# Gated token mixing, expert feed-forward layers and causal multi-head rotary attention

A Trainium2 kernel in raw Bass, and a series of changes to it. Each change is traced through the code, then its result is given.

The kernel runs its work as passes: `token_pass` for groups of 512 tokens, `moe_pass` for eight experts, and `row_max_pass` and `sequence_pass` for causal attention over sequences of 1024 tokens. In the passes `sp` moves data between DRAM and SBUF, `pe` multiplies and transposes into PSUM, and `act`, `pool` and `dve` evaluate activations, normalisation and sums. Each engine has its own instruction stream, and counting semaphores that are never lowered inside a pass order the streams; many waits use values computed from the loop index. `sequence_pass` overlaps three sequences: it loads and prepares `p`, attends over `b` and finishes and stores `q`, with three slots of `x` taken as `p % 3`. `row_max_pass`, `moe_pass` and the shifted form of `sequence_pass` run only if a flag is set.

## The inputs

The reference program's inputs, by name, type and shape:

~~~text
L0_attn_x: float32 [16, 1024, 256]
L0_attn_W_in: float32 [256, 512]
L0_attn_b_in: float32 [512]
L0_attn_basis_real: float32 [512, 8]
L0_attn_basis_imag: float32 [512, 8]
L0_attn_ln_w: float32 [16]
L0_attn_ln_b: float32 [16]
L0_attn_theta: float32 [8]
L0_attn_omega: float32 [8]
L0_attn_sigma: float32 [8]
L0_attn_W_sp: float32 [8, 512]
L0_attn_b_sp: float32 [512]
L0_attn_W_g: float32 [512, 512]
L0_attn_b_g: float32 [512]
L0_attn_W_out: float32 [512, 256]
L0_attn_b_out: float32 [256]
L0_attn_norm_w: float32 [256]
L0_attn_norm_b: float32 [256]
L0_ffn_gate_w: float32 [8, 256]
L0_ffn_w1: float32 [8, 256, 256]
L0_ffn_b1: float32 [8, 256]
L0_ffn_w2: float32 [8, 256, 256]
L0_ffn_b2: float32 [8, 256]
L1_attn_Wq: float32 [256, 256]
L1_attn_Wk: float32 [256, 256]
L1_attn_Wv: float32 [256, 256]
L1_attn_Wo: float32 [256, 256]
L1_ffn_base_w: float32 [256, 256]
L1_ffn_base_b: float32 [256]
L1_ffn_gate_w: float32 [10, 256]
L1_ffn_lora_A: float32 [8, 16, 256]
L1_ffn_lora_B: float32 [8, 256, 16]
~~~

## The kernel

This version passes the check below. Parts that the changes do not touch are left out, as marked.

~~~python
from contextlib import ExitStack, contextmanager
import concourse.bass as bass
from concourse import mybir
F32 = mybir.dt.float32
BF16 = mybir.dt.bfloat16
U32 = mybir.dt.uint32
I32 = mybir.dt.int32
ACT = mybir.ActivationFunctionType
ALU = mybir.AluOpType
AX = mybir.AxisListType
P = 128
D = 256
DC = D // P
S = 1024
TS = S // P
DIN = 512
FC = DIN // P
E0 = 8
E1 = 10
NT = 8
RANK = 16
NZ = NT * RANK
NZG = NZ + E1
H = 16
HD = 16
HG = 4
NHG = H // HG
QC = 512
NQC = S // QC
KQ = QC // P
GT = 4
GTOK = GT * P
EPS = 1e-5
MASKED = -1e30
D_LIMIT = 1e30
INV_D_LIMIT = 1e25
SLOTS = 6
QPARTS = [0, 0, 0, 1, 1, 2]
KPARTS = [0, 1, 2, 0, 1, 0]
ROWS = SLOTS * HD
RUNS = (((0, 0, 1), (1, 0, 1), (2, 0, 2), (4, 1, 2)), ((0, 0, 3), (3, 0, 2), (5, 0, 1)))
VW = HD + 1
STEPS = NHG * sum(KQ * (qc + 1) for qc in range(NQC))
def at(buf, k):
    if isinstance(k, int):
        return buf[:, k]
    return buf[:, bass.ds(k, 1)].squeeze(1)
def row_bcast(ap, n, shape):
    return ap.unsqueeze(1).to_broadcast(shape)
class Pools:
    def __init__(self, nc, ctx, prefix):
        self.nc, self.ctx, self.prefix, self.sems = nc, ctx, prefix, []
    def sb(self, name, shape, dt=F32):
        return self.ctx.enter_context(self.nc.sbuf_tensor(self.prefix + name, shape, dt))
    def ps(self, name, shape, dt=F32):
        return self.ctx.enter_context(self.nc.psum_tensor(self.prefix + name, shape, dt))
    def sem(self, name):
        self.sems.append(self.nc.alloc_semaphore(self.prefix + name))
        return self.sems[-1]
# ... lines 60 to 64 left out
def only_if(eng, flag):
    if flag is None:
        yield
    else:
        value = eng.value_load(flag, min_val=0, max_val=1)
        with eng.If(value == 1):
            yield
        with eng.Else():
            eng.nop()
        eng.nop()
def norm_stats(dve, rows, stats, moments):
    for t in range(GT):
        dve.bn_stats(stats[:, t, :], rows(t))
    dve.drain()
    for t in range(GT):
        last = dve.bn_aggr(moments[:, t, :], stats[:, t, :])
    return last
# ... lines 82 to 85 left out
def norm_apply(dve, out, rows, moments, rstd):
    for t in range(GT):
        last = dve.tensor_scalar(out[:, t, :], rows(t), moments[:, t, 0:1], rstd[:, t:t + 1], ALU.subtract, ALU.mult)
    return last
def token_pass(nc, io, const, stage, mix, src, fallback, dst):
    n_groups = io["tokens"] // GTOK
    pre = f"t{stage}_"
    with ExitStack() as ctx:
# ... lines 94 to 117 left out
        if mix:
# ... lines 119 to 137 left out
            moments3_ready, rstd3_ready = m.sem("moments3_ready"), m.sem("rstd3_ready")
            xn3_ready, turned3, xn3T_ready = m.sem("xn3_ready"), m.sem("turned3"), m.sem("xn3T_ready")
            stored, slot_waited = m.sem("stored"), m.sem("slot_waited")
        rT, rT_ready = (xn3T, xn3T_ready) if mix else (xnT, xnT_ready)
        src_g, dst_g, fb_g = (None if a is None else a.rearrange("(g t p) d -> g p t d", t=GT, p=P)
                              for a in (src, dst, fallback))
        def dram_at(v, g):
            return v[g] if isinstance(g, int) else v[bass.ds(g, 1)].squeeze(0)
        ctx.callback(m.free_sems)
        block = ctx.enter_context(nc.Block())
        @block.sync
        def _(sp):
            def load_from(v):
                def load(g):
                    sp.dma_start(at(x, g % 4), dram_at(v, g)).then_inc(loaded, 16)
                return load
            def run(load):
                def slot_done(g):
                    if mix:
                        sp.wait_ge(x_new, g + 1)
                        sp.dma_start(dram_at(dst_g, g), at(x, g % 4)).then_inc(stored, 16)
                        sp.wait_ge(stored, g * 16 + 16)
                        sp.sem_inc(slot_waited, 1)
                    else:
                        sp.wait_ge(xn_ready, g + 1)
                load(0)
                sp.wait_ge(loaded, 16)
                load(1)
                with sp.Fori(0, n_groups - 2) as g:
                    slot_done(g)
                    sp.wait_ge(loaded, g * 16 + 32)
                    load(g + 2)
                slot_done(n_groups - 2)
                slot_done(n_groups - 1)
            sp.dma_start(gate[:], io["gate0T"].rearrange("(c p) e -> p c e", p=P)).then_inc(weights, 16)
            if mix:
                for buf, name in ((w_inT, "w_inT"), (w_g, "w_g"), (w_out, "w_out")):
                    sp.dma_start(buf[:], io[name].rearrange("(c p) e -> p c e", p=P)).then_inc(weights, 16)
                for buf, name in ((b_in, "b_in"), (b_g, "b_g"), (b_sp, "b_sp"), (b_out, "b_out"),
                                  (norm_w, "norm_w"), (norm_b, "norm_b")):
                    sp.dma_start(buf[:], io[name]).then_inc(weights, 16)
            if fallback is None:
                run(load_from(src_g))
            else:
                kept = sp.value_load(const["flag"][0:1, stage - 1:stage], min_val=0, max_val=1)
                with sp.If(kept == 1):
                    run(load_from(fb_g))
                with sp.Else():
                    run(load_from(src_g))
                sp.nop()
            if mix:
                sp.wait_ge(stored, 16 * n_groups)
        n_weights = 16 * (10 if mix else 1)
        @block.tensor
        def _(pe):
# ... lines 193 to 216 left out
            def log_turn(g):
                pe.wait_ge(logT_copied, g + 1)
                pe.wait_ge(group_done, g + 1)
                pe.sem_inc(log_waited, 1)
                for t in range(GT):
                    last = pe.transpose(ps_log[:, t * E0:(t + 1) * E0], logT[:, t * P:(t + 1) * P],
# ... lines 223 to 248 left out
            else:
# ... lines 250 to 252 left out
                with pe.Fori(1, n_groups) as g:
                    turn(xn, g, xn_ready, turned)
                    mix_gate(g)
                    mix_out(g)
                    turn(xn3, g - 1, xn3_ready, turned3)
                    log_parts(g - 1)
                    log_turn(g - 1)
                turn(xn3, n_groups - 1, xn3_ready, turned3)
                log_parts(n_groups - 1)
                log_turn(n_groups - 1)
# ... lines 263 to 265 left out
        def _(act):
            if mix:
                act.wait_ge(folded_pe, 1)
                for c in range(DC):
                    act.activation(w_ig[:, c, :], psG[c][:], ACT.Copy).then_inc(folded, 1)
            def copy_turned(g, done_sem, out, out_ready):
                for c in range(DC):
                    act.wait_ge(done_sem, g * DC + c + 1)
                    act.activation(out[:, c, :], psT[c][:], ACT.Copy).then_inc(out_ready, 1)
            def copy_logT(g):
                act.wait_ge(logT_ready, g + 1)
                act.activation(logT[:], ps_logT[0:E0, :], ACT.Copy).then_inc(logT_copied, 1)
            def silus(g):
                for f in range(FC):
                    act.wait_ge(gate_ready, g * FC + f + 1)
                    act.activation(silu[:, f, :], psG[f % 2][:], ACT.Silu, bias=b_ig[:, f:f + 1]).then_inc(gate_silu, 1)
            if not mix:
                with act.Fori(0, n_groups) as g:
                    copy_turned(g, turned, xnT, xnT_ready)
                    copy_logT(g)
            else:
                act.sem_inc(gate_silu, 2)
                act.wait_ge(folded, 4)
                copy_turned(0, turned, xnT, xnT_ready)
                silus(0)
                with act.Fori(1, n_groups) as g:
                    copy_turned(g, turned, xnT, xnT_ready)
                    silus(g)
                    copy_turned(g - 1, turned3, xn3T, xn3T_ready)
                    copy_logT(g - 1)
                copy_turned(n_groups - 1, turned3, xn3T, xn3T_ready)
                copy_logT(n_groups - 1)
        @block.gpsimd
        def _(pool):
            def rstd_of(g, ready, mom, ve, rs, done_sem):
                pool.wait_ge(ready, g + 1)
                norm_rstd(pool, mom, ve[:], rs[:], const["eps"][:], const["minus_half"][:]).then_inc(done_sem, 1)
            def shifted(g):
                pool.wait_ge(xn_ready, g + 1)
                pool.tensor_tensor(at(xn_b, g % 2), xn[:], row_bcast(b_out[:], GT, [P, GT, D]), ALU.add)
                pool.tensor_tensor(at(x_b, g % 2), at(x, g % 4), row_bcast(norm_b[:], GT, [P, GT, D]),
                                   ALU.add).then_inc(shifted_ready, 1)
            if not mix:
                with pool.Fori(0, n_groups) as g:
                    rstd_of(g, moments_ready, moments, var_eps, rstd, rstd_ready)
            else:
                pool.wait_ge(weights, n_weights)
                rstd_of(0, moments_ready, moments, var_eps, rstd, rstd_ready)
                shifted(0)
                with pool.Fori(1, n_groups) as g:
                    rstd_of(g, moments_ready, moments, var_eps, rstd, rstd_ready)
                    shifted(g)
                    rstd_of(g - 1, moments2_ready, moments2, var_eps2, rstd2, rstd2_ready)
                    rstd_of(g - 1, moments3_ready, moments3, var_eps3, rstd3, rstd3_ready)
                rstd_of(n_groups - 1, moments2_ready, moments2, var_eps2, rstd2, rstd2_ready)
                rstd_of(n_groups - 1, moments3_ready, moments3, var_eps3, rstd3, rstd3_ready)
        @block.vector
        def _(dve):
            if mix:
# ... lines 325 to 329 left out
                dve.tensor_tensor(b_ig[:], ps_log[:, 0:FC], b_g[:], ALU.add).then_inc(folded, 1)
                dve.sem_inc(r_ready, 2)
            dve.memset(tally[:], 0.0)
            dve.sem_inc(group_done, 1)
            def normalise(g):
                dve.wait_ge(loaded, g * 16 + 16)
                rows = lambda t: at(x, g % 4)[:, t, :]
                norm_stats(dve, rows, stats, moments).then_inc(moments_ready, 1)
                dve.wait_ge(rstd_ready, g + 1)
                if not isinstance(g, int) or g > 0:
                    dve.wait_ge(turned, g * DC)
                    if mix:
                        dve.wait_ge(shifted_ready, g)
                norm_apply(dve, xn, rows, moments, rstd).then_inc(xn_ready, 1)
            def mix_sums(g):
                dve.wait_ge(shifted_ready, g + 1)
                for u in range(GT // 2):
                    dve.wait_ge(mixed, g * 2 + u + 1)
                    dve.tensor_tensor(r[:, 2 * u:2 * u + 2, :], psY[u][:], at(xn_b, g % 2)[:, 2 * u:2 * u + 2, :],
                                      ALU.add).then_inc(r_ready, 1)
                dve.drain()
                norm_stats(dve, lambda t: r[:, t, :], stats2, moments2).then_inc(moments2_ready, 1)
                dve.wait_ge(rstd2_ready, g + 1)
                for t in range(GT):
                    dve.tensor_scalar(r[:, t, :], r[:, t, :], moments2[:, t, 0:1], rstd2[:, t:t + 1],
                                      ALU.subtract, ALU.mult)
                dve.drain()
                dve.tensor_tensor(r[:], r[:], row_bcast(norm_w[:], GT, [P, GT, D]), ALU.mult)
                dve.drain()
                dve.tensor_tensor(at(x, g % 4), r[:], at(x_b, g % 2), ALU.add).then_inc(x_new, 1)
                dve.drain()
                rows = lambda t: at(x, g % 4)[:, t, :]
                norm_stats(dve, rows, stats3, moments3).then_inc(moments3_ready, 1)
                dve.wait_ge(rstd3_ready, g + 1)
                if not isinstance(g, int) or g > 0:
                    dve.wait_ge(turned3, g * DC)
                norm_apply(dve, xn3, rows, moments3, rstd3).then_inc(xn3_ready, 1)
            def route(g):
                dve.wait_ge(log_ready, g + 1)
                dve.tensor_copy(logits[:], ps_log[:, 0:GT * E0]).then_inc(group_done, 1)
                dve.drain()
                for t in range(GT):
                    dve.max(best[:, t, :], logits[:, t, :])
                dve.drain()
                for t in range(GT):
                    dve.max_index(best_at[:, t, :], best[:, t, :], logits[:, t, :])
                dve.drain()
                for k, chosen in ((0, chosen0), (1, chosen1)):
                    dve.tensor_tensor(chosen[:], const["iota0"][:], best_at[:, :, k:k + 1].to_broadcast([P, GT, E0]),
                                      ALU.is_equal)
                dve.drain()
                dve.tensor_tensor(tally[:], tally[:], chosen0[:], ALU.add)
                dve.drain()
                dve.tensor_tensor(tally[:], tally[:], chosen1[:], ALU.add)
# ... lines 384 to 406 left out
def moe_pass(nc, io, const, stage, src, dst):
    n_groups = io["tokens"] // GTOK
    with ExitStack() as ctx:
# ... lines 410 to 430 left out
        hidden_made, silu_made = m.sem("hidden_made"), m.sem("silu_made")
        y_made, y_taken, x_new = m.sem("y_made"), m.sem("y_taken"), m.sem("x_new")
        src_g, dst_g = (a.rearrange("(g t p) d -> g p t d", t=GT, p=P) for a in (src, dst))
        flag = const["flag"][0:1, stage:stage + 1]
# ... lines 435 to 437 left out
        def _(sp):
            with only_if(sp, flag):
                sp.dma_start(gate[:], io["gate0T"].rearrange("(c p) e -> p c e", p=P)).then_inc(weights, 16)
                sp.dma_start(w1[:], io["w1T"].rearrange("e (c p) f -> p e c f", p=P)).then_inc(weights, 16)
                sp.dma_start(w2[:], io["w2T"].rearrange("e (c p) f -> p e c f", p=P)).then_inc(weights, 16)
                sp.dma_start(b1[:], io["b1"]).then_inc(weights, 16)
                sp.dma_start(b2[:], io["b2"]).then_inc(weights, 16)
                with sp.Fori(0, n_groups) as g:
                    sp.dma_start(x[:], src_g[bass.ds(g, 1)].squeeze(0)).then_inc(loaded, 16)
                    sp.wait_ge(x_new, g + 1)
                    sp.dma_start(dst_g[bass.ds(g, 1)].squeeze(0), x[:]).then_inc(stored, 16)
                    sp.wait_ge(stored, g * 16 + 16)
                    sp.sem_inc(slot_waited, 1)
        @block.tensor
        def _(pe):
            with only_if(pe, flag):
                pe.wait_ge(weights, 80)
                with pe.Fori(0, n_groups) as g:
                    pe.wait_ge(xn_ready, g + 1)
                    for c in range(DC):
                        for t in range(GT):
                            last = pe.transpose(psT[c][:, t * P:(t + 1) * P], xn[:, t, c * P:(c + 1) * P],
                                                const["ident"][:])
                        last.then_inc(turned, 1)
                    pe.wait_ge(xnT_ready, g * DC + DC)
                    for t in range(GT):
                        for c in range(DC):
                            last = pe.matmul(ps_log[:, t * E0:(t + 1) * E0], xnT[:, c, t * P:(t + 1) * P],
                                             gate[:, c, :], start=(c == 0), stop=(c == DC - 1))
                    last.then_inc(log_ready, 1)
                    for e in range(E0):
                        n = g * (E0 * 2) + e * 2
                        for f in range(DC):
                            pe.wait_ge(silu_made, n + f + 1)
                            for c in range(DC):
                                last = pe.matmul(psH[f][:], w1[:, e, c, f * P:(f + 1) * P], xnT[:, c, :],
                                                 start=(c == 0), stop=(c == DC - 1))
                            last.then_inc(hidden_made, 1)
                        pe.wait_ge(silu_made, n + 4)
                        for u in range(2):
                            pe.wait_ge(y_taken, n + u + 1)
                            for t in range(2):
                                tok = slice((2 * u + t) * P, (2 * u + t + 1) * P)
                                for f in range(DC):
                                    last = pe.matmul(psY[u][:, t, :], hidden[:, f, tok], w2[:, e, f, :],
                                                     start=(f == 0), stop=(f == DC - 1))
                            last.then_inc(y_made, 1)
        @block.scalar
        def _(act):
            with only_if(act, flag):
                act.sem_inc(silu_made, 2)
                act.wait_ge(weights, 80)
                with act.Fori(0, n_groups) as g:
                    for c in range(DC):
                        act.wait_ge(turned, g * DC + c + 1)
                        act.activation(xnT[:, c, :], psT[c][:], ACT.Copy).then_inc(xnT_ready, 1)
                    act.wait_ge(gap_ready, g + 1)
                    act.activation(share[:], share[:], ACT.Exp).then_inc(exp_ready, 1)
                    for e in range(E0):
                        n = g * (E0 * 2) + e * 2
                        act.wait_ge(y_made, n)
                        for f in range(DC):
                            act.wait_ge(hidden_made, n + f + 1)
                            act.activation(hidden[:, f, :], psH[f][:], ACT.Silu, bias=b1[:, e, f:f + 1])\
                               .then_inc(silu_made, 1)
        @block.gpsimd
        def _(pool):
            with only_if(pool, flag):
                with pool.Fori(0, n_groups) as g:
                    pool.wait_ge(moments_ready, g + 1)
                    norm_rstd(pool, moments, var_eps[:], rstd[:], const["eps"][:],
                              const["minus_half"][:]).then_inc(rstd_ready, 1)
        @block.vector
        def _(dve):
            with only_if(dve, flag):
                dve.sem_inc(y_taken, 2)
                dve.wait_ge(weights, 80)
                with dve.Fori(0, n_groups) as g:
                    rows = lambda t: x[:, t, :]
# ... lines 517 to 549 left out
                    for e in range(E0):
                        for u in range(2):
                            dve.wait_ge(y_made, g * (E0 * 2) + e * 2 + u + 1)
                            dve.tensor_tensor(y[:], psY[u][:], row_bcast(b2[:, e, :], 2, [P, 2, D]), ALU.add)\
                               .then_inc(y_taken, 1)
                            dve.drain()
                            for t in range(2):
# ... lines 557 to 563 left out
TAIL = STEPS
PREP = {
# ... lines 566 to 576 left out
POST = {
# ... lines 578 to 583 left out
BANKED = {"turn", "zg", "zturn", "y", "qk", "v", "wo", "denom"}
SLOT_OF, SLOT_END = [], []
for _hg in range(NHG):
    for _qc in range(NQC):
        SLOT_OF += [(_hg, _qc, _kb) for _kb in range(KQ * (_qc + 1))]
        SLOT_END.append(len(SLOT_OF) - 1)
NSLOTS = len(SLOT_END)
HGSTEPS = STEPS // NHG
COPY_AT = {min(e + 1, TAIL): n for n, e in enumerate(SLOT_END)}
DENOM_AT = {min(e + 2, TAIL): n for n, e in enumerate(SLOT_END)}
def banked(table):
    return sum(kind in BANKED for items in table.values() for kind, _ in items)
N_PREP, N_POST = banked(PREP), banked(POST)
class Uses:
    def __init__(self):
        self.base, self.k = 0, 0
    def next(self):
        self.k += 1
        return self.base + self.k
    def so_far(self):
        return self.base + self.k
# ... lines 605 to 607 left out
    def leave(self, turns, per_turn):
        self.base, self.k = self.start + turns * per_turn, 0
def row_max_pass(nc, io, const):
    NB = io["tokens"] // S
    with ExitStack() as ctx:
# ... lines 613 to 616 left out
        rest, part = m.sb("rest", [HG * TS, P]), m.sb("part", [HG * TS, 3, P], BF16)
        s_tile = [m.ps(f"s_tile{k}", [P, S]) for k in range(2)]
        turned = m.ps("turned", [P, QC])
        rows_loaded, part_stored, tabled = m.sem("rows_loaded"), m.sem("part_stored"), m.sem("tabled")
        scored, maxed, max_ready = m.sem("scored"), m.sem("maxed"), m.sem("max_ready")
        max_turned, part_ready, waited = m.sem("max_turned"), m.sem("part_ready"), m.sem("waited")
        parts_r = io["parts"].rearrange("b a c e (i g j) t -> b g a (c e i) (j t)", g=NHG, j=HG)
        shift_w = io["shift"].rearrange("b c (g j) (u p) -> b g (j u) c p", j=HG, p=P)
        flag = const["flag"][0:1, 2:3]
        NSC = HG * TS
        ctx.callback(m.free_sems)
        block = ctx.enter_context(nc.Block())
        @block.sync
        def _(sp):
            with only_if(sp, flag):
                with sp.Fori(0, NB) as b:
                    for hg in range(NHG):
                        src = parts_r[bass.ds(b, 1)].squeeze(0)[hg]
                        sp.wait_ge(maxed, (b * NHG + hg) * NSC)
                        for a, buf in ((0, q_rows), (1, k_rows)):
                            for slot, c, n in RUNS[a]:
                                sp.dma_start(buf[slot * HD:(slot + n) * HD].rearrange("r h t -> r (h t)"),
                                             src[a, c * HD:(c + n) * HD]).then_inc(rows_loaded, 16)
                        sp.wait_ge(part_ready, b * NHG + hg + 1)
                        for c in range(3):
                            sp.dma_start(shift_w[bass.ds(b, 1)].squeeze(0)[hg, :, c], part[:, c, :])\
                              .then_inc(part_stored, 16)
                        sp.wait_ge(part_stored, (b * NHG + hg) * 48 + 48)
                        sp.sem_inc(waited, 1)
        @block.gpsimd
        def _(pool):
            with only_if(pool, flag):
                pool.memset(identb[:], 0.0)
                pool.memset(mask[:], 0.0)
                pool.drain()
                pool.affine_select(out=identb[:], in_=identb[:], compare_op=ALU.not_equal, fill=1.0,
                                   base=0, pattern=[[-1, P]], channel_multiplier=1)
                pool.affine_select(out=mask[:], in_=mask[:], compare_op=ALU.is_ge, fill=MASKED,
                                   base=0, pattern=[[-1, P]], channel_multiplier=1)
                pool.drain()
                pool.sem_inc(tabled, 1)
        @block.tensor
        def _(pe):
            with only_if(pe, flag):
                pe.wait_ge(tabled, 1)
                with pe.Fori(0, NB) as b:
                    for hg in range(NHG):
                        base = (b * NHG + hg) * NSC
                        pe.wait_ge(rows_loaded, (b * NHG + hg) * 112 + 112)
                        for n in range(NSC):
                            h, qt = n // TS, n % TS
                            tile = s_tile[n % 2]
                            if n >= 2:
                                pe.wait_ge(maxed, base + n - 1)
                            for k0 in range(0, (qt + 1) * P, QC):
                                k1 = min(k0 + QC, (qt + 1) * P)
                                pe.matmul(tile[:, k0:k1], q_rows[:, h, qt * P:(qt + 1) * P], k_rows[:, h, k0:k1],
                                          start=True, stop=True)
                            pe.matmul(tile[:, qt * P:(qt + 1) * P], identb[:], mask[:], start=False, stop=True,
                                      skip_group_check=True).then_inc(scored, 1)
                        pe.wait_ge(max_ready, b * NHG + hg + 1)
                        pe.transpose(turned[0:NSC, 0:P], row_max[:], const["ident"][:]).then_inc(max_turned, 1)
        @block.vector
        def _(dve):
            with only_if(dve, flag):
                with dve.Fori(0, NB) as b:
                    for hg in range(NHG):
                        base = (b * NHG + hg) * NSC
                        for n in range(NSC):
                            qt = n % TS
                            dve.wait_ge(scored, base + n + 1)
                            dve.tensor_reduce(row_max[:, n:n + 1], s_tile[n % 2][:, 0:(qt + 1) * P], AX.X, ALU.max)\
                               .then_inc(maxed, 1)
                        dve.drain()
                        dve.sem_inc(max_ready, 1)
                        dve.wait_ge(max_turned, b * NHG + hg + 1)
                        dve.wait_ge(part_stored, (b * NHG + hg) * 48)
                        dve.tensor_scalar(row_maxT[:], turned[0:NSC, 0:P], -1.0, None, ALU.mult)
                        dve.drain()
                        dve.tensor_copy(part[:, 0, :], row_maxT[:])
                        dve.drain()
                        dve.tensor_tensor(rest[:], row_maxT[:], part[:, 0, :], ALU.subtract)
                        dve.drain()
                        dve.tensor_copy(part[:, 1, :], rest[:])
                        dve.drain()
                        dve.tensor_tensor(part[:, 2, :], rest[:], part[:, 1, :], ALU.subtract).then_inc(part_ready, 1)
def sequence_pass(nc, io, const, shifted):
    NB = io["tokens"] // S
    n_rows = ROWS + (3 if shifted else 0)
    per_rows = 16 * (8 if shifted else 7)
    flag = const["flag"][0:1, 2:3] if shifted else None
    with ExitStack() as ctx:
        m = Pools(nc, ctx, "r_" if shifted else "s_")
        x = m.sb("x", [P, 3, TS, D])
        w_ag, w_base, w_b = m.sb("w_ag", [P, DC, NZG]), m.sb("w_base", [P, DC, D]), m.sb("w_b", [P, D])
        half_b = m.sb("half_b", [P, D])
        w_qk = m.sb("w_qk", [P, 2, DC, D])
        w_v, w_o = m.sb("w_v", [P, DC, D]), m.sb("w_o", [P, NHG, D])
        cos, sin = m.sb("cos", [P, S]), m.sb("sin", [P, S])
        identb, mask = m.sb("identb", [P, P], BF16), m.sb("mask", [P, P], BF16)
# ... lines 717 to 721 left out
        sums, recip = m.sb("sums", [P, 2, QC]), m.sb("recip", [P, QC])
        attn = m.sb("attn", [P, NHG, S])
        rope = m.sb("rope", [P, 4, QC])
        turned_qk, rest = m.sb("turned_qk", [P, 2, QC]), m.sb("rest", [P, 2, QC])
# ... lines 726 to 748 left out
        weights, tabled, halved = m.sem("weights"), m.sem("tabled"), m.sem("halved")
        x_loaded, x_stored = m.sem("x_loaded"), m.sem("x_stored")
        scored = [m.sem(f"scored{p}") for p in range(2)]
        exped = [m.sem(f"exped{p}") for p in range(2)]
        used, copied = m.sem("used"), m.sem("copied")
        checked, rotated, attn_ready = m.sem("checked"), m.sem("rotated"), m.sem("attn_ready")
        part_ready = [m.sem(f"part_ready{c}") for c in range(3)]
        part_stored = [m.sem(f"part_stored{c}") for c in range(3)]
        rest_ready = m.sem("rest_ready")
        rows_loaded = [m.sem(f"rows_loaded{k}") for k in range(2)]
# ... lines 759 to 765 left out
        def dram_at(vw, b):
            return vw[b] if isinstance(b, int) else vw[bass.ds(b, 1)].squeeze(0)
        def sequences(eng, iteration, uses_a, uses_b):
            iteration(None, 0, None)
            iteration(0, 1, None)
            with eng.Fori(1, NB - 1) as b:
                uses_a.enter(b - 1, N_PREP)
                uses_b.enter(b - 1, N_POST + NSLOTS)
                iteration(b, b + 1, b - 1)
            uses_a.leave(NB - 2, N_PREP)
            uses_b.leave(NB - 2, N_POST + NSLOTS)
            iteration(NB - 1, None, NB - 2)
            iteration(None, None, NB - 1)
        ctx.callback(m.free_sems)
        block = ctx.enter_context(nc.Block())
        @block.sync
        def _(sp):
            with only_if(sp, flag):
                bank_b = Uses()
                for buf, name in ((w_ag, "w_agT"), (w_base, "w_baseT"), (w_v, "w_vT")):
                    sp.dma_start(buf[:], io[name].rearrange("(c p) e -> p c e", p=P)).then_inc(weights, 16)
                sp.dma_start(w_qk[:, 0], io["w_qT"].rearrange("(c p) e -> p c e", p=P)).then_inc(weights, 16)
                sp.dma_start(w_qk[:, 1], io["w_kT"].rearrange("(c p) e -> p c e", p=P)).then_inc(weights, 16)
                for buf, name in ((w_b, "w_b"), (half_b, "base_b"), (cos, "cos"), (sin, "sin")):
                    sp.dma_start(buf[:], io[name]).then_inc(weights, 16)
                sp.wait_ge(tabled, 1)
                for hg in range(NHG):
                    for j in range(HG):
                        h = hg * HG + j
                        sp.dma_start(w_o[32 * j:32 * j + HD, hg, :],
                                     io["w_oT"][h * HD:(h + 1) * HD, :]).then_inc(weights, 16)
                def rows(b, hg):
                    k = hg % 2
                    if not (isinstance(b, int) and b == 0 and hg < 2):
                        sp.wait_ge(used, b * STEPS + HGSTEPS * (hg - 1) + 2)
                    span = slice(hg * HG * S, (hg + 1) * HG * S)
                    for a, buf in ((0, q_rows), (1, k_rows)):
                        for slot, c, n in RUNS[a]:
                            sp.dma_start(buf[slot * HD:(slot + n) * HD, k, :, :].rearrange("r h t -> r (h t)"),
                                         dram_at(parts_r, b)[a, c * HD:(c + n) * HD, span]).then_inc(rows_loaded[k], 16)
                    if shifted:
                        sp.dma_start(q_rows[ROWS:n_rows, k], dram_at(io["shift"], b)[:, hg * HG:(hg + 1) * HG, :])\
                          .then_inc(rows_loaded[k], 16)
                def store_part(b, j, c):
                    a, g = j % 2, j // 2
                    sp.wait_ge(part_ready[c], b * 4 + j + 1)
                    sp.dma_start(dram_at(parts_w, b)[a, c, :, :, g * QC:(g + 1) * QC], part[c][:]).then_inc(part_stored[c], 16)
                def iteration(b, p, q):
                    for s in range(STEPS + 1):
                        if s == 0 and p is not None:
                            if not isinstance(p, int) or p >= 3:
                                sp.wait_ge(x_stored, (p - 2) * 16)
                            sp.dma_start(at(x, p % 3), dram_at(x_in, p)).then_inc(x_loaded, 16)
                        if b is not None and s in (HGSTEPS, 2 * HGSTEPS):
                            rows(b, s // HGSTEPS + 1)
                        if p is not None:
                            for kind, j in PREP.get(s, ()):
                                if kind == "high":
                                    store_part(p, j, 0)
                                if kind == "mid":
                                    store_part(p, j, 1)
                                if kind == "low":
                                    store_part(p, j, 2)
                                    if j == 3:
                                        for c in range(3):
                                            sp.wait_ge(part_stored[c], p * 64 + 64)
                                        rows(p, 0)
                        if q is not None:
                            for kind, _ in POST.get(s, ()):
                                if kind in BANKED:
                                    bank_b.next()
                                if kind == "store":
                                    sp.wait_ge(post.free, bank_b.so_far() + 1)
                                    sp.dma_start(dram_at(x_out, q), at(x, q % 3)).then_inc(x_stored, 16)
                        if b is not None and s in DENOM_AT:
                            bank_b.next()
                    if p is not None:
                        rows(p, 1)
                sequences(sp, iteration, Uses(), bank_b)
                sp.wait_ge(x_stored, 16 * NB)
        @block.tensor
        def _(pe):
            with only_if(pe, flag):
                bank_a, bank_b = Uses(), Uses()
                def fill(side, uses):
                    n = uses.next()
                    pe.wait_ge(side.free, n)
                def side_item(side, uses, kind, k, b):
                    if kind in BANKED:
                        fill(side, uses)
                    if kind == "turn":
                        g, c = k // 2, k % 2
                        pe.wait_ge(side.xn_ready, b * side.norms + g + 1)
                        for t in range(GT):
                            last = pe.transpose(side.bank[:, t * P:(t + 1) * P], side.xn[:, t, c * P:(c + 1) * P],
                                                const["ident"][:])
                        last.then_inc(side.full, 1)
                    if kind == "zg":
# ... lines 864 to 898 left out
                    if kind == "wo":
                        pe.wait_ge(attn_ready, b * NSLOTS + NSLOTS)
                        for t in range(2):
                            for hg in range(NHG):
                                last = pe.matmul(side.bank[:, t * D:(t + 1) * D],
                                                 attn[:, hg, (2 * k + t) * P:(2 * k + t + 1) * P], w_o[:, hg, :],
                                                 start=(hg == 0), stop=(hg == NHG - 1))
                        last.then_inc(side.full, 1)
                def score(b, s):
# ... lines 908 to 961 left out
                if shifted:
                    pe.wait_ge(ones_ready, 1)
                pe.sem_inc(used, 2)
                sequences(pe, iteration, bank_a, bank_b)
                if not shifted:
                    pe.wait_ge(copied, NB * NSLOTS + 2)
                    pe.wait_ge(seen_ready, 1)
                    for c in range(2):
# ... lines 970 to 975 left out
        def _(act):
            with only_if(act, flag):
                bank_a, bank_b = Uses(), Uses()
                def side_item(side, uses, kind, k, b):
# ... lines 980 to 992 left out
                    if kind == "high":
                        act.wait_ge(rotated, b * 4 + k + 1)
                        if not isinstance(b, int) or b * 4 + k > 0:
                            act.wait_ge(part_stored[0], (b * 4 + k) * 16)
                        act.activation(part[0][:], turned_qk[:], ACT.Copy).then_inc(part_ready[0], 1)
                    if kind == "mid":
                        act.wait_ge(rest_ready, b * 4 + k + 1)
                        if not isinstance(b, int) or b * 4 + k > 0:
                            act.wait_ge(part_stored[1], (b * 4 + k) * 16)
                        act.activation(part[1][:], rest[:], ACT.Copy).then_inc(part_ready[1], 1)
                def exps(b, s):
# ... lines 1004 to 1026 left out
                for p in range(2):
                    act.sem_inc(exped[p], 1)
                sequences(act, iteration, bank_a, bank_b)
        @block.gpsimd
        def _(pool):
            with only_if(pool, flag):
                bank_a, bank_b = Uses(), Uses()
                def side_item(side, uses, kind, k, b):
# ... lines 1035 to 1044 left out
                    if kind == "high":
                        pool.wait_ge(side.free, uses.so_far() + 1)
                        if not isinstance(b, int) or b * 4 + k > 0:
                            pool.wait_ge(part_ready[0], b * 4 + k)
                        pool.tensor_tensor(turned_qk[:, 0, :], rope[:, 0, :], rope[:, 2, :], ALU.subtract)
                        pool.tensor_tensor(turned_qk[:, 1, :], rope[:, 1, :], rope[:, 3, :], ALU.add).then_inc(rotated, 1)
                    if kind == "mid":
                        pool.wait_ge(part_ready[0], b * 4 + k + 1)
                        if not isinstance(b, int) or b * 4 + k > 0:
                            pool.wait_ge(part_ready[1], b * 4 + k)
                        pool.tensor_tensor(rest[:], turned_qk[:], part[0][:], ALU.subtract).then_inc(rest_ready, 1)
                    if kind == "low":
                        pool.wait_ge(part_ready[1], b * 4 + k + 1)
                        if not isinstance(b, int) or b * 4 + k > 0:
                            pool.wait_ge(part_stored[2], (b * 4 + k) * 16)
                        pool.tensor_tensor(part[2][:], rest[:], part[1][:], ALU.subtract).then_inc(part_ready[2], 1)
                def iteration(b, p, q):
# ... lines 1062 to 1089 left out
                pool.drain()
                pool.sem_inc(tabled, 1)
                sequences(pool, iteration, bank_a, bank_b)
                pool.drain()
                pool.sem_inc(seen_ready, 1)
        @block.vector
        def _(dve):
            with only_if(dve, flag):
                bank_a, bank_b = Uses(), Uses()
                def side_item(side, uses, kind, k, b):
# ... lines 1100 to 1108 left out
                    if kind == "norm":
                        g = k % 2
                        dve.wait_ge(side.rstd_ready, b * side.norms + k + 1)
                        before = uses.so_far()
                        if not isinstance(before, int) or before > 0:
                            dve.wait_ge(side.full, before)
                        rows = lambda t: at(x, b % 3)[:, GT * g + t, :]
# ... lines 1116 to 1164 left out
                    if kind == "qk":
                        j, eo = k // 2, k % 2
                        g = j // 2
                        dve.wait_ge(side.full, n)
                        if not isinstance(b, int) or b * 4 + j > 0:
                            dve.wait_ge(rotated, b * 4 + j)
                        tok = slice(g * QC, (g + 1) * QC)
# ... lines 1172 to 1181 left out
                def copy_sums(b, n):
                    dve.wait_ge(used, b * STEPS + SLOT_END[n] + 3)
                    if not isinstance(b, int) or b * NSLOTS + n >= 2:
                        dve.wait_ge(checked, b * NSLOTS + n - 1)
                    dve.tensor_copy(sums[:, n % 2, :], o_bank[n % 2][:]).then_inc(copied, 1)
                def divide(b, n):
                    k = bank_b.next()
                    dve.wait_ge(post.full, k)
                    if not isinstance(b, int) or b * NSLOTS + n > 0:
                        dve.wait_ge(checked, b * NSLOTS + n)
                    dve.reciprocal(recip[:], post.bank[:]).then_inc(post.free, 1)
# ... lines 1193 to 1212 left out
                dve.drain()
                dve.sem_inc(halved, 1)
                dve.sem_inc(prep.free, 1)
                dve.sem_inc(post.free, 1)
# ... lines 1217 to 1245 left out
            def _(pool):
                pool.memset(const["ident"][:], 0.0)
                pool.memset(const["ones"][:], 1.0)
                pool.memset(const["eps"][:], EPS)
                pool.memset(const["minus_half"][:], -0.5)
                pool.drain()
                pool.affine_select(out=const["ident"][:], in_=const["ident"][:], compare_op=ALU.not_equal, fill=1.0,
                                   base=0, pattern=[[-1, P]], channel_multiplier=1)
                pool.iota(const["iota0"][:], pattern=[[0, GT], [1, E0]], base=0, channel_multiplier=0,
                          allow_small_or_imprecise_dtypes=True).then_inc(built, 1)
                pool.wait_ge(built, 1)
# ... lines 1257 to 1266 left out
    def rows(a):
        return c(np.broadcast_to(a, (P, a.shape[-1])))
    def column(a):
        return c(a.reshape(-1, P).T)
    def pairs(w):
        return c(w.reshape(H, HD // 2, 2, D).transpose(2, 1, 0, 3).reshape(D, D).T)
# ... lines 1273 to 1291 left out
def kernel(**inputs):
# ... lines 1293 to 1300 left out
    io = {name: nc.dram_tensor(name, a.shape, mybir.dt.from_np(a.dtype), kind="ExternalInput").ap()
# ... lines 1302 to 1304 left out
    for name in ("x_moe", "x_mix"):
        io[name] = nc.dram_tensor(name, (tokens, D), F32).ap()
    io["parts"] = nc.dram_tensor("parts", (shape[0], 2, 3, 2, P, S), BF16).ap()
    io["shift"] = nc.dram_tensor("shift", (shape[0], 3, H, S), BF16).ap()
    io["out"] = nc.dram_tensor("out", (tokens, D), F32, kind="ExternalOutput").ap()
# ... lines 1310 to 1313 left out
~~~

## The check

Each version is built for the chip and then run in the instruction-level simulator with its race detector on. The run must end, and the outputs must be finite and agree with the reference within bounds. A version can fail by a data race (a PSUM bank conflict among them), a semaphore race, a deadlock, NaN or inf, wrong values, a read of memory that it has not written, or a refusal by the build. The simulator fills memory that was never written with NaN and refuses most reads of bytes that still belong to an earlier tile.

## Change 1, to the kernel above

This one passes the check and is taken as given; a later change starts from it.

~~~diff
--- before.py
+++ after.py
@@ -361,8 +361,6 @@
                 rows = lambda t: at(x, g % 4)[:, t, :]
                 norm_stats(dve, rows, stats3, moments3).then_inc(moments3_ready, 1)
                 dve.wait_ge(rstd3_ready, g + 1)
-                if not isinstance(g, int) or g > 0:
-                    dve.wait_ge(turned3, g * DC)
                 norm_apply(dve, xn3, rows, moments3, rstd3).then_inc(xn3_ready, 1)
             def route(g):
                 dve.wait_ge(log_ready, g + 1)
@@ -495,7 +493,7 @@
                     act.activation(share[:], share[:], ACT.Exp).then_inc(exp_ready, 1)
                     for e in range(E0):
                         n = g * (E0 * 2) + e * 2
-                        act.wait_ge(y_made, n)
+                        act.wait_ge(y_taken, n + 2)
                         for f in range(DC):
                             act.wait_ge(hidden_made, n + f + 1)
                             act.activation(hidden[:, f, :], psH[f][:], ACT.Silu, bias=b1[:, e, f:f + 1])\
@@ -632,7 +630,6 @@
                 with sp.Fori(0, NB) as b:
                     for hg in range(NHG):
                         src = parts_r[bass.ds(b, 1)].squeeze(0)[hg]
-                        sp.wait_ge(maxed, (b * NHG + hg) * NSC)
                         for a, buf in ((0, q_rows), (1, k_rows)):
                             for slot, c, n in RUNS[a]:
                                 sp.dma_start(buf[slot * HD:(slot + n) * HD].rearrange("r h t -> r (h t)"),
@@ -690,7 +687,6 @@
                         dve.drain()
                         dve.sem_inc(max_ready, 1)
                         dve.wait_ge(max_turned, b * NHG + hg + 1)
-                        dve.wait_ge(part_stored, (b * NHG + hg) * 48)
                         dve.tensor_scalar(row_maxT[:], turned[0:NSC, 0:P], -1.0, None, ALU.mult)
                         dve.drain()
                         dve.tensor_copy(part[:, 0, :], row_maxT[:])
@@ -782,6 +778,7 @@
         def _(sp):
             with only_if(sp, flag):
                 bank_b = Uses()
+                sp.sem_inc(x_stored, 16)
                 for buf, name in ((w_ag, "w_agT"), (w_base, "w_baseT"), (w_v, "w_vT")):
                     sp.dma_start(buf[:], io[name].rearrange("(c p) e -> p c e", p=P)).then_inc(weights, 16)
                 sp.dma_start(w_qk[:, 0], io["w_qT"].rearrange("(c p) e -> p c e", p=P)).then_inc(weights, 16)
@@ -814,7 +811,7 @@
                     for s in range(STEPS + 1):
                         if s == 0 and p is not None:
                             if not isinstance(p, int) or p >= 3:
-                                sp.wait_ge(x_stored, (p - 2) * 16)
+                                sp.wait_ge(x_stored, (p - 1) * 16)
                             sp.dma_start(at(x, p % 3), dram_at(x_in, p)).then_inc(x_loaded, 16)
                         if b is not None and s in (HGSTEPS, 2 * HGSTEPS):
                             rows(b, s // HGSTEPS + 1)
@@ -842,7 +839,7 @@
                     if p is not None:
                         rows(p, 1)
                 sequences(sp, iteration, Uses(), bank_b)
-                sp.wait_ge(x_stored, 16 * NB)
+                sp.wait_ge(x_stored, 16 * NB + 16)
         @block.tensor
         def _(pe):
             with only_if(pe, flag):
~~~

## Change 2, to the kernel above

~~~diff
--- before.py
+++ after.py
@@ -842,7 +842,7 @@
                     if p is not None:
                         rows(p, 1)
                 sequences(sp, iteration, Uses(), bank_b)
-                sp.wait_ge(x_stored, 16 * NB)
+                sp.wait_ge(x_stored, 16 * NB + 16)
         @block.tensor
         def _(pe):
             with only_if(pe, flag):
~~~

The change raises the last wait of `sp` in `sequence_pass` from `16 * NB` to `16 * NB + 16` on `x_stored`. Two things are to be checked: whether every store into `x_out` has landed when `sp` passes that wait, and whether the increments of `x_stored` over the whole pass add up to the value waited for.

Each store into `x_out` is issued by `sp` with `.then_inc(x_stored, 16)`, and `sequences` hands out each `q` once. The loop over `b` from 1 to `NB - 2` stores 0 to `NB - 3`, and the two calls after it store `NB - 2` and `NB - 1`. That is `NB` stores. When `x_stored` stands at `16 * NB`, all sixteen increments of every store have arrived, so all of `x_out` has landed at that value already.

The raised wait asks for 16 more, one store beyond the last. No `sem_inc` on `x_stored` opens the pass, so the semaphore counts from 0, and the store is the only line that adds to it. `sequences(sp, iteration, Uses(), bank_b)` has returned before the wait, so `sp` has issued every store it will issue.

The count therefore rises to `16 * NB` and stops, 16 short. `sp` stays at its last wait. The other engines run to the end of their streams, and none of them adds to `x_stored`; the block cannot end without `sp`, and nothing moves again.

Verdict: it deadlocks.

Result: the version deadlocked.

~~~text
DeadlockException: Deadlock detected!
simulate(): machine quiescent with 5 timeline(s) still parked — deadlock:
  The program has branches, so an instruction said to be still to come may never run.
  Core 0: SP is stuck at I-8951 (UnconditionalBranch, just after kernel.py:839): s_x_stored (Sem123) is 256 and must be >= 272. Everything found on this core that adds to it has run; SP I-2840 (DMACopy, kernel.py:839) is the last in program order.
  Core 0: PE is stuck at I-8959 (EventSemaphore, just after kernel.py:973): barrier_Pool_Activation_PE_DVE_SP_release (Sem97) is 0 and must be >= 1. PL I-8966 (EventSemaphore) would add 4, but comes 1 instruction after I-8965, where PL is stuck; 8 more instructions would add to it.
[cut]
~~~

## Change 3, on top of change 1

~~~diff
--- before.py
+++ after.py
@@ -811,7 +811,7 @@
                     for s in range(STEPS + 1):
                         if s == 0 and p is not None:
                             if not isinstance(p, int) or p >= 3:
-                                sp.wait_ge(x_stored, (p - 1) * 16)
+                                sp.wait_ge(x_stored, (p - 2) * 16)
                             sp.dma_start(at(x, p % 3), dram_at(x_in, p)).then_inc(x_loaded, 16)
                         if b is not None and s in (HGSTEPS, 2 * HGSTEPS):
                             rows(b, s // HGSTEPS + 1)
~~~

The change lowers the wait before the load of `x` in `sequence_pass` from `(p - 1) * 16` to `(p - 2) * 16`, with the opening `sp.sem_inc(x_stored, 16)` kept. Two things are to be checked: whether the store of sequence `p - 3` has finished reading `at(x, p % 3)` before the load overwrites it, and whether the final wait for `16 * NB + 16` is reached exactly when all stores have landed.

Before the load of `p`, the stores of 0 to `p - 3` are issued, and `x_stored` began at 16. The value `(p - 2) * 16` therefore needs only the stores up to `p - 4`. Those are complete: the iteration that loaded `p - 1` waited for `part_stored[c]` at full count, on `[P, 2, QC]` tiles spread over sixteen engines. By the Trainium skill's page "DMA: Bandwidth & Descriptors", each engine's increment lands after all earlier writes of that engine, so the wait meets a count already reached.

The store of `p - 3` reads `at(x, p % 3)` and the load writes it. Both are `sp` DMAs over the same 128 partitions, so each partition goes through one engine and one queue. The same page has the earlier descriptor done reading when the later one completes, which is the order that this reuse needs.

At the end, the opening 16 and `NB` stores of 16 make `16 * NB + 16`. That is the total, so the last wait passes only with every store landed, and the total is reached.

Verdict: it passes the check.

Result: the version passed the check.

## Change 4, to the kernel above

~~~diff
--- before.py
+++ after.py
@@ -814,7 +814,7 @@
                     for s in range(STEPS + 1):
                         if s == 0 and p is not None:
                             if not isinstance(p, int) or p >= 3:
-                                sp.wait_ge(x_stored, (p - 2) * 16)
+                                sp.wait_ge(x_stored, (p - 1) * 16)
                             sp.dma_start(at(x, p % 3), dram_at(x_in, p)).then_inc(x_loaded, 16)
                         if b is not None and s in (HGSTEPS, 2 * HGSTEPS):
                             rows(b, s // HGSTEPS + 1)
~~~

The change raises the wait before the load of `x` in `sequence_pass` from `(p - 2) * 16` to `(p - 1) * 16` on `x_stored`. Two things are to be checked: whether the store of sequence `p - 3` has finished reading `at(x, p % 3)` before the load, and whether the stores that `sp` issues ahead of the wait can bring `x_stored` to the value waited for.

The load of `p` writes slot `p % 3`, last used by sequence `p - 3`. `sp` issues the store of `q` later in an iteration than the load of `p`, and `sequences` pairs them as `iteration(b, b + 1, b - 1)`, so `q` is `p - 2`. Ahead of the load stand the stores of 0 to `p - 3`, which is `p - 2` of them. A count of `(p - 2) * 16` already means that sequence `p - 3` has left the slot.

The raised wait asks for one store more, that of `p - 2`, and this store comes after the wait in the same stream. The calls for `p` = 0 and 1 skip the wait, because both are Python integers below 3, and they pass `q` as None, so they store nothing. The first trip of the loop has `b` = 1, `p` = 2 and `q` = 0. `x_stored` is 0 and the wait asks for `(2 - 1) * 16`, which is 16.

Every DMA that adds to `x_stored` is a store behind the wait, the first being that of sequence 0 in that trip. `sp` blocks itself, sequence 2 is never loaded, `x_loaded` stays at 32, and the other engines run dry.

Verdict: it deadlocks.

Result: the version deadlocked.

~~~text
DeadlockException: Deadlock detected!
simulate(): machine quiescent with 6 timeline(s) still parked — deadlock:
  Core 0: SP waits for an instruction of its own.
  The program has branches, so an instruction said to be still to come may never run.
  Core 0: SP is stuck at I-17308 (FusedRegOps, just before kernel.py:818): s_x_stored (Sem123) is 0 and must be >= 16. SP I-2695 (DMACopy, kernel.py:839) would add 16, but comes 27 instructions after this wait, on the same engine; 2 more instructions would add to it.
  Core 0: DVE is stuck at I-17359 (FusedRegOps, just before kernel.py:77): s_x_loaded (Sem122) is 32 and must be >= 48. SP I-2627 (DMACopy, kernel.py:818) would add 16, but comes 2 instructions after I-17308, where SP is stuck.
[cut]
~~~
